# A change to a kernel

A Trainium2 kernel in raw Bass. Each change is traced through the code before it is run; then its result is given, and at the end why.

## The inputs

From the reference program:

~~~python
kernel_name = 'mk_adaln_ffn_d2_seqx_r8_23f270'
~~~

The reference program's inputs, by name, type and shape:

~~~text
x: float32 [2, 512, 128]
cond_1024: float32 [2, 128]
mask_Bx1x1xS_ff0: float32 [2, 1, 1, 512]
L0_cond_c_attn_w: float32 [128, 384]
L0_cond_c_attn_b: float32 [384]
L0_cond_c_proj_w: float32 [128, 128]
L0_cond_c_proj_b: float32 [128]
L0_cond_uk_w: float32 [128, 128]
L0_cond_uk_b: float32 [128]
L0_cond_uv_w: float32 [128, 128]
L0_cond_uv_b: float32 [128]
L0_ffn_expert_tokens: float32 [8, 128]
L0_ffn_W1: float32 [8, 128, 512]
L0_ffn_b1: float32 [8, 512]
L0_ffn_W2: float32 [8, 512, 512]
L0_ffn_b2: float32 [8, 512]
L0_ffn_W3: float32 [8, 512, 128]
L0_ffn_b3: float32 [8, 128]
L1_cond_weight: float32 [1, 128, 128, 1]
L1_ffn_gate_w: float32 [128, 8]
L1_ffn_c_fc: float32 [8, 128, 512]
L1_ffn_fc_bias: float32 [8, 1, 512]
L1_ffn_c_proj: float32 [8, 512, 128]
L1_ffn_proj_bias: float32 [8, 1, 128]
~~~

## The kernel

This version passes the check below. Parts that the changes do not touch are left out, as marked.

~~~python
from contextlib import ExitStack
import concourse.bass as bass
from concourse import mybir
ALU = mybir.AluOpType
ACT = mybir.ActivationFunctionType
F32 = mybir.dt.float32
BF16 = mybir.dt.bfloat16
F16 = mybir.dt.float16
I32 = mybir.dt.int32
U32 = mybir.dt.uint32
AX_X = mybir.AxisListType.X
P = 128
B, S, D = 2, 512, 128
R = S // P
# ... lines 15 to 18 left out
E = 8
HID = 512
HC = HID // P
# ... lines 22 to 31 left out
NB = (2 * B * S + E * (P - 1)) // P
CAP = int(1.25 * B * S * 2 / E)
CT = -(-CAP // P)
# ... lines 35 to 44 left out
LEAD, UNROLL = 3, 4
LOOPS = (NB - LEAD - 4) // UNROLL
REST = LEAD + LOOPS * UNROLL
# ... lines 48 to 63 left out
def build(nc, x, cond, mask, attn_w, attn_b, proj_w, proj_b, uk_w, uk_b, uv_w, uv_b,
          et, W1, b1, W2, b2, W3, b3, l1w, gate_w, c_fc, fc_b, c_proj, pr_b, out):
    ctx = ExitStack()
    with ctx:
# ... lines 68 to 74 left out
        x0_d = dram("x0_slots", (E * SLOTS0, 2 * D + 2), F16)
        x1_d = dram("x1_slots", (DUMP1 + P, D + 1), F32)
        y0_d = dram("y0_rows", (FREE1, D), F32)
        y1_d = dram("y1_rows", (FREE1 + E * CT * P, D), F32)
        def sb(name, shape, dt=F32, stack=ctx):
            return stack.enter_context(nc.sbuf_tensor(name, shape, dt))
        w2_sb = [[sb(f"w2_sb{k}{q}", [P, E * HID], F16) for q in range(2)] for k in range(HC)]
        zeros = w2_sb[HC - 1][0]
        w1_sb = [[sb(f"w1_sb{m}{q}", [P, E * P], F16) for q in range(2)] for m in range(HC)]
        w_ring = [sb(f"w_ring{n}", [P, E, P]) for n in range(W_RING)]
        x_sb = sb("x_sb", [P, B, R, D])
        sent = sb("sent", [P, B, 2, R, D + 1])
        ident = sb("ident", [P, P])
        identh = sb("identh", [P, P], F16)
# ... lines 89 to 93 left out
        gate_sb = sb("gate_sb", [P, E])
        wc_sb = sb("wc_sb", [P, B, P])
        wcT_sb = sb("wcT_sb", [P, B, P])
        iota_e = sb("iota_e", [P, R, E])
        base0 = sb("base0", [P, E])
# ... lines 99 to 104 stand in the diff
        is_free = sb("is_free", [P, CT])
        top_v = sb("top_v", [P, B, R, 8])
        top_i = sb("top_i", [P, B, R, 8], U32)
        top_f = sb("top_f", [P, B, R, 8])
        oh = sb("oh", [P, 2, B, R, E])
        ohsum = sb("ohsum", [P, B, R, E])
        cnt = sb("cnt", [P, 2, B, E])
        cntb = sb("cntb", [P, 2, B, E], BF16)
        rank = sb("rank", [P, 2, B, R, E])
        pick = sb("pick", [P, 2, B, R, E])
        slot_f = sb("slot_f", [P, 2, B, R])
        rank_f = sb("rank_f", [P, 2, B, R])
        keep = sb("keep", [P, 2, B, R])
        slot0 = sb("slot0", [P, 2, B, R], I32)
        slot1 = sb("slot1", [P, 2, B, R], I32)
# ... lines 120 to 177 left out
        b3_sb = sb("b3_sb", [P, E * D])
        fc_sb = sb("fc_sb", [P, E, HID])
        cp_sb = sb("cp_sb", [P, E, HC, D])
        prb_sb = sb("prb_sb", [P, E, D])
        back = sb("back", [P, 2, B, R, D])
# ... lines 183 to 185 left out
        xcT = sb("xcT", [P, B, R, P])
# ... lines 187 to 200 left out
        (x_in, rows_in, wqkv_in, uk_in, cond_in, mask_in, misc_in, b3_in, w_hi, w_lo, l1w_in,
         zero_out) = sems(
            "x_in rows_in wqkv_in uk_in cond_in mask_in misc_in b3_in w_hi w_lo l1w_in "
            "zero_out")
        w_in = [sem(f"w_in{n}") for n in range(W_RING)]
        pool_step, dve_step, act_step, ident_ready, consts, zeroed = sems(
            "pool_step dve_step act_step ident_ready consts zeroed")
# ... lines 208 to 215 left out
        a_done, a_used, m_parts, s_done, exp_done, pv_done, o_ready, cnt_ready, slot_ready, tab_ready = sems(
            "a_done a_used m_parts s_done exp_done pv_done o_ready cnt_ready slot_ready tab_ready")
        qka_in = [sem(f"qka_in{n}") for n in range(2)]
        qkb_in = [sem(f"qkb_in{n}") for n in range(2)]
        sent0, tx_done, xgT_ready, mm1_done, gelu1_done, h1_ready, mm2_done, gelu2_done, h2_ready, \
            mm3_done, y_ready = sems(
                "sent0 tx_done xgT_ready mm1_done gelu1_done h1_ready mm2_done gelu2_done h2_ready "
                "mm3_done y_ready")
        hi1_ready, hi2_ready, z_copied, tz_done = sems("hi1_ready hi2_ready z_copied tz_done")
# ... lines 225 to 233 stand in the diff
        tg_in = [sem(f"tg_in{n}") for n in range(2)]
        z_out = [sem(f"z_out{n}") for n in range(2)]
        back1_in = [sem(f"back1_in{n}") for n in range(B)]
        def stepper(eng, stepped):
            steps = 0
            def step(ins):
                nonlocal steps
                steps += 1
                ins.then_inc(stepped, 1)
                eng.wait_ge(stepped, steps)
# ... lines 244 to 254 left out
        def b_pieces():
            out = [[] for _ in range(groups + 1)]
            for c in range(groups * KC + 1):
                n, kc = divmod(c, KC)
# ... lines 259 to 261 left out
                if c:
                    out[n] += [("pv", *divmod(c - 1, KC))]
            out[groups - 1] += out.pop()
            return out
        def tail(b):
            out = [("on", b, 0), ("on", b, 1), ("onT", b, 0), ("on", b, 2), ("onT", b, 1), ("on", b, 3),
                   ("onT", b, 2), ("onT", b, 3)]
            return out + [("aT", b), ("route", b), ("a", b), ("count", b)]
        def merged(one, two):
            at = sorted([((i + 0.5) / len(one), 0, p) for i, p in enumerate(one)]
                        + [((i + 0.5) / len(two), 1, p) for i, p in enumerate(two)], key=lambda q: q[:2])
# ... lines 273 to 275 left out
        for n in range(groups + LAG):
            first = a_pieces(n) if n < groups + 1 else []
            if n == groups - 1:
                first = first + tail(0)
            schedule += merged(first, by_group[n - LAG] if n >= LAG else [])
        schedule += tail(1) + [("total",)]
        a_order = [p for p in schedule if p[0] not in ("s", "pv")]
        a_at = {p: i for i, p in enumerate(a_order)}
        pair = [ctx.enter_context(nc.psum_tensor(f"pair{n}", [P, 2, 512], F32)) for n in range(2)]
# ... lines 285 to 290 stand in the diff
            return n * (NU + 1) + k
        def p_index(n, k):
            return n * NU + k - 1
        def chunk_of(w):
            n, k = divmod(w, NU)
# ... lines 296 to 300 left out
        def table(eng, row, first, n):
            _, values = nc.values_load_multi_w_load_instructions(
                tab[0:1, row, bass.ds(first, n)], engines=[eng], min_val=0,
                max_val=(E - 1) if row == 0 else E * SLOTS0 - P,
                skip_runtime_bounds_check_because="the table's values are clamped when it is made")
            return values
        def w_tile(n):
            cols_of = lambda c: slice(c * P, (c + 1) * P)
            by_expert = lambda t, at: t[:, :].rearrange("p (e n) -> p e n", e=E)[:, :, at]
            if n < HC * HC:
                k, m = divmod(n, HC)
# ... lines 312 to 320 left out
        def _(sp):
            sp.dma_start(x_sb[:, :, :, :], x.rearrange("b (p r) d -> p b r d", r=R)).then_inc(x_in, 16)
            for at_row, n, src in (
# ... lines 324 to 332 left out
                sp.dma_start(rows_sb[at_row:at_row + n, :], src).then_inc(rows_in, 16)
            def store_parts(b):
                for i in range(2):
                    n = 2 * b + i
                    sp.wait_ge(parts_ready, n + 1)
# ... lines 338 to 342 left out
            sp.wait_ge(consts, 1)
# ... lines 344 to 350 left out
            sp.wait_ge(mask_ready, 1)
# ... lines 352 to 356 left out
            def rows_stored(b):
                sp.wait_ge(rows_out[2 * b], 16 * len(Q_PART))
                sp.wait_ge(rows_out[2 * b + 1], 16 * len(K_PART))
                sp.wait_ge(krest_out[b], 16 * 6)
            def load_a(n):
                b, g = divmod(n, NG)
                if n >= 2:
                    sp.wait_ge(a_done, a_at[("score", n - 2, KC - 1, G // 2 - 1)] + 1)
                sp.dma_start(qa[:, n % 2], q_rows_d[b][:, g * G:(g + 1) * G, :]).then_inc(qka_in[n % 2], 16)
                sp.dma_start(ka[:, n % 2], k_rows_d[b][0:MAX_ROW, g * G:(g + 1) * G, :]
                             ).then_inc(qka_in[n % 2], 16)
            def load_b(n):
                b, g = divmod(n, NG)
                if n >= 2:
                    sp.wait_ge(s_done, s_index(n - 1, 0))
                sp.dma_start(qb[0:MAX_ROW, n % 2], q_rows_d[b][:, g * G:(g + 1) * G, :]
                             ).then_inc(qkb_in[n % 2], 16)
                sp.dma_start(kb[:, n % 2], k_rows_d[b][:, g * G:(g + 1) * G, :]).then_inc(qkb_in[n % 2], 16)
                sp.wait_ge(a_used, a_at[("maxT", n)] + 1)
                for m in range(3):
                    sp.dma_start(qb[MAX_ROW + m:MAX_ROW + m + 1, n % 2], mrow[m * G:(m + 1) * G, n % 2, :]
# ... lines 378 to 384 left out
            sp.wait_ge(a_done, 1)
            sp.wait_ge(a_used, 1)
# ... lines 387 to 390 left out
            def load_block(j, c, first):
                i, s, _ = block_of(j, c)
                if later(i, 2):
                    sp.wait_ge(xgT_ready, i - 1)
                sp.dma_start(xg[:, s], x0_d[bass.ds(first, P), :]
                             ).then_inc(xg_in[s], 16)
            def collect(src, signals):
                by_token = src[1:FREE1].rearrange("(k b p r) d -> k b p r d", k=2, b=B, r=R)
# ... lines 399 to 404 stand in the diff
            first = table(mybir.EngineType.SP, 1, 0, LEAD)
            for i in range(LEAD):
                load_block(0, i, first[i])
            with sp.Fori(0, LOOPS) as j:
                first = table(mybir.EngineType.SP, 1, UNROLL * j + LEAD, UNROLL)
                for n in range(UNROLL):
                    load_block(j, LEAD + n, first[n])
            first = table(mybir.EngineType.SP, 1, REST, NB - REST)
            for i in range(REST, NB):
                load_block(0, i, first[i - REST])
            for s in range(2):
                sp.wait_ge(y_out[s], 16 * ((NB - s + 1) // 2))
            collect(y0_d, back_in)
            def load_expert(e):
                if e >= 2:
                    sp.wait_ge(tgT_ready, e - 1)
                whole = e * CAP + (CT - 1) * P
                sp.dma_start(tg[:, e % 2, 0:CT - 1], x1_d[e * CAP:whole, :]
                             .rearrange("(c p) d -> p c d", p=P)).then_inc(tg_in[e % 2], 16)
                sp.dma_start(tg[0:LAST, e % 2, CT - 1], x1_d[whole:whole + LAST, :]
                             ).then_inc(tg_in[e % 2], 16)
            sp.wait_ge(sent1, 16 * B * R * 2)
            for e in range(E):
                load_expert(e)
            for s in range(2):
                sp.wait_ge(z_out[s], 16 * CT * (E // 2))
            collect(y1_d, back1_in)
            for b in range(B):
                sp.wait_ge(r_ready, R * (b + 1))
                sp.dma_start(out[b].rearrange("(p r) d -> p r d", r=R), x_sb[:, b]).then_inc(out_sent, 16)
            sp.wait_ge(out_sent, 16 * B)
        @block.gpsimd
        def _(pool):
            step = stepper(pool, pool_step)
            step(pool.memset(ident[:, :], 0.0))
            pool.affine_select(out=ident[:, :], in_=ident[:, :], compare_op=ALU.not_equal, fill=1.0, base=0,
                               pattern=[[-1, P]], channel_multiplier=1).then_inc(ident_ready, 1)
            for t, v in ((identb, 0.0), (identh, 0.0), (causal_a, 0.0), (causal_b, 0.0), (tri, 1.0),
                         (onesb, 1.0), (hmask, 1.0)):
                last = pool.memset(t[:, :], v)
# ... lines 445 to 474 left out
            for b in range(B):
                for k in range(2):
                    pool.iota(sent[:, b, k].bitcast(I32)[:, :, D], [[1, R]], base=1 + (k * B + b) * S,
                              channel_multiplier=R)
            pool.iota(free_row[:, :, :], [[CT * P, E], [P, CT]], base=FREE1, channel_multiplier=1, **any_f)
            pool.iota(dump[:, :], [[0, 1]], base=DUMP1, channel_multiplier=1, **any_f).then_inc(consts, 1)
# ... lines 481 to 489 left out
            x0_clear = x0_d.rearrange("(n p w) c -> n p w c", p=P, w=CLEAR_ROWS)
            x1_clear = x1_d[0:DUMP1].rearrange("(p w) d -> p w d", p=P)
            y1_clear = y1_d[1:FREE1].rearrange("(p w) d -> p w d", p=P)
            def zero_rows(n, width):
                return zeros[:, 0:width].rearrange("p (o c) -> p o c", o=1).broadcast_to([P, n, width])
            clears = [(x0_clear[n], zero_rows(CLEAR_ROWS, 2 * D + 2)) for n in range(N_CLEAR - 2)]
            clears += [(x1_clear, zero_rows(DUMP1 // P, 2 * D + 2).bitcast(F32)),
                       (y1_clear, zero_rows(2 * B * S // P, 2 * D).bitcast(F32))]
            for n in range(W_TILES - W_RING):
# ... lines 499 to 534 stand in the diff
                    k = P if c < CT - 1 else LAST
                    pool.indirect_dma_start(
                        y1_d, bass.IndirectOffsetOnAxis(ap=id1[0:k, e % 4, c:c + 1], axis=0),
                        z_sb[0:k, e % 2, c, :], None).then_inc(z_out[e % 2], 16)
        @block.scalar
        def _(act):
# ... lines 541 to 543 left out
            act.dma_start(vb_bc[:, :], attn_b[2 * D:3 * D].partition_broadcast(P)).then_inc(misc_in, 16)
            act.dma_start(lw_sb, l1w.rearrange("a o i c -> (a o) (i c)")).then_inc(cond_in, 16)
            for b in range(B):
                act.dma_start(cond_bc[:, b, :], cond[b].partition_broadcast(P)).then_inc(cond_in, 16)
            act.dma_start(mask_sb[:, :], mask.rearrange("b i j s -> (b i j) s")).then_inc(mask_in, 16)
            act.dma_start(proj_sb[:, :], proj_w).then_inc(misc_in, 16)
            act.dma_start(projb_bc[:, :], proj_b.partition_broadcast(P)).then_inc(misc_in, 16)
            act.dma_start(gate_sb[:, :], gate_w).then_inc(misc_in, 16)
            act.wait_ge(var_ready, 1)
            act.activation(nrm[:, :, 2], nrm[:, :, 1], ACT.Sqrt).then_inc(sqrt_ready, 1)
            for n in range(2 * B):
                b, i = divmod(n, 2)
# ... lines 556 to 558 left out
                act.copy(part[:, n, 0, 0:w], src).then_inc(hi_ready, 1)
                act.wait_ge(mid_ready, n + 1)
                act.copy(part[:, n, 1, 0:w], res[:, i, 0:w]).then_inc(act_step, 1)
            def high_part(n):
                act.wait_ge(w_in[n % W_RING], 16 * (n // W_RING + 1))
                if n == (HC - 1) * HC:
# ... lines 565 to 570 stand in the diff
                    continue
                _, n, k = piece
                v = s_index(n, k)
                if v in high_at:
                    high_part(high_at.index(v))
                act.wait_ge(s_done, v + 1)
                if k == 0:
                    if n >= 2:
                        act.wait_ge(pv_done, (n - 2) * KC + 1)
                    act.activation(pimg[:, n % 2, :], bank(4 + v % 3), ACT.Exp).then_inc(exp_done, 1)
# ... lines 581 to 586 left out
                act.activation(p_ring[:, w % P_RING, 0:width], bank(4 + v % 3)[:, 0:width], ACT.Exp
                               ).then_inc(exp_done, 1)
            act.wait_ge(pv_done, groups * KC)
            act.wait_ge(a_done, a_at[("on", B - 1, R - 1)] + 1)
            for n in range(W_EARLY, W_TILES):
                high_part(n)
            def hidden_units(i, e, got, to, bias_row, done):
                for c in range(HC):
                    ins = act.activation(to[:, c * P:(c + 1) * P], got[:, c * P:(c + 1) * P], ACT.Gelu,
                                         bias=cols[:, bass.ds(e * HC + (bias_row + c), 1)], scale=DOWN)
# ... lines 597 to 602 left out
                hidden_units(i, e, bank(1 + s), h32[:, 0], ROW_B1, gelu1_done)
            def gelu2(j, c, e):
                i, s, _ = block_of(j, c)
                act.wait_ge(tz_done, i + 1)
# ... lines 607 to 612 stand in the diff
            gelu1(0, 0, of[0])
            gelu1(0, 1, of[1])
            for i in range(LEAD):
# ... lines 616 to 621 left out
                    gelu2(j, LEAD + n, of[n])
            of = table(mybir.EngineType.Activation, 0, REST, NB - REST)
            for i in range(REST, NB):
# ... lines 625 to 630 stand in the diff
                for c in range(HC):
                    act.wait_ge(fc_done, e * HC + c + 1)
                    if e >= 2 and c == 0:
                        act.wait_ge(z_done, e - 1)
                    act.activation(hT[:, e % 2, c, :], bank(2 + c % 2)[:, 0:CAP], ACT.Gelu,
# ... lines 636 to 638 left out
        def _(pe):
            mm, tr = pe.matmul, pe.transpose
            pe.wait_ge(ident_ready, 1)
            pe.wait_ge(x_in, 16)
            for b in range(B):
                for r in range(R):
                    ins = tr(bank(b)[:, r * P:(r + 1) * P], x_sb[:, b, r, :], ident[:, :])
# ... lines 646 to 648 left out
            tr(bank(2)[:, 0:N_ROWS], rows_sb[0:N_ROWS, :], ident[0:N_ROWS, 0:N_ROWS])
            tr(bank(2)[:, P:2 * P], uk_sb, ident[:, :])
            tr(bank(2)[:, 2 * P:3 * P], uv_sb, ident[:, :]).then_inc(cols_done, 1)
            pe.wait_ge(xT_ready, 1)
            pe.wait_ge(wqkv_in, 16)
            mm(bank(4), wqkv[:, 0:D], xT[:, 0, :], start=True, stop=True).then_inc(qkv_done, 1)
            mm(bank(5), wqkv[:, D:2 * D], xT[:, 0, :], start=True, stop=True).then_inc(qkv_done, 1)
# ... lines 656 to 660 left out
            mm(bank(6), wqkv[:, 0:D], xT[:, 1, :], start=True, stop=True).then_inc(qkv_done, 1)
            mm(bank(7), wqkv[:, D:2 * D], xT[:, 1, :], start=True, stop=True).then_inc(qkv_done, 1)
# ... lines 663 to 693 left out
            def score(n, t, hp):
# ... lines 695 to 697 left out
                for i in range(2):
                    j = 2 * hp + i
                    to = a_bank(("score", n, t, hp))[:, i, :]
# ... lines 701 to 704 left out
            def second_scores(n, k):
                v = s_index(n, k)
                to = bank(4 + v % 3)
# ... lines 708 to 742 left out
            for piece in schedule:
# ... lines 744 to 750 left out
                if a_at[piece] >= 2:
                    pe.wait_ge(a_used, a_at[piece] - 1)
                to = a_bank(piece)[:, 0, :]
                if kind == "score":
                    ins = score(*arg)
                elif kind == "maxT":
                    pe.wait_ge(m_parts, arg[0] + 1)
                    to = to.bitcast(BF16)
# ... lines 759 to 766 left out
                elif kind == "onT":
                    b, r = arg
                    pe.wait_ge(a_used, a_at[("on", b, r)] + 1)
                    ins = tr(to[:, 0:P], on_sb[:, r % 2].rearrange("p h d -> p (h d)"), ident[:, :])
                elif kind == "aT":
                    b, = arg
                    pe.wait_ge(misc_in, 64)
                    pe.wait_ge(a_used, a_at[("onT", b, R - 1)] + 1)
# ... lines 775 to 780 left out
                elif kind == "route":
                    b, = arg
                    pe.wait_ge(a_used, a_at[("aT", b)] + 1)
# ... lines 784 to 795 left out
                ins.then_inc(a_done, 1)
            def transpose_x(j, c):
# ... lines 798 to 801 left out
                to = bank(0).bitcast(F16)
# ... lines 803 to 845 left out
            pe.wait_ge(a_used, len(a_order))
# ... lines 847 to 871 left out
            for i in range(REST, NB):
                second_layer(0, i, of[i + 1 - REST])
                if i + 2 < NB:
                    first_layer(0, i + 2, of[i + 3 - REST])
                if i + 3 < NB:
                    transpose_x(0, i + 3)
# ... lines 878 to 906 stand in the diff
                    pe.wait_ge(tgT_ready, e - 1)
                for c in range(CT):
                    k = P if c < CT - 1 else LAST
                    ins = tr(bank(e % 2)[:, c * P:c * P + k], tg[0:k, e % 2, c, 0:D], ident[0:k, 0:k])
                ins.then_inc(tt_done, 1)
            def hidden(e):
                pe.wait_ge(tgT_ready, e + 1)
                for c in range(HC):
# ... lines 915 to 917 left out
                    mm(bank(2 + c % 2)[:, 0:CAP], fc_sb[:, e, c * P:(c + 1) * P], tgT[:, e % 2, :],
                       start=True, stop=True).then_inc(fc_done, 1)
            def project(e):
# ... lines 921 to 923 left out
                for t in range(CT):
                    k = P if t < CT - 1 else LAST
                    for c in range(HC):
# ... lines 927 to 933 stand in the diff
            for e in range(E):
                if e + 1 < E:
                    hidden(e + 1)
# ... lines 937 to 940 left out
        def _(dve):
            step = stepper(dve, dve_step)
            tt, ts, copy = dve.tensor_tensor, dve.tensor_scalar, dve.tensor_copy
# ... lines 944 to 946 left out
            for b in range(B):
                step(dve.scalar_tensor_tensor(out=wc_sb[:, b, :], in0=lw_sb, scalar=float(D) ** -0.5,
                                              in1=cond_bc[:, b, :], op0=ALU.mult, op1=ALU.mult))
                step(dve.tensor_tensor_reduce(out=sq_sb, in0=wc_sb[:, b, :], in1=wc_sb[:, b, :], scale=1.0,
                                              scalar=0.0, op0=ALU.mult, op1=ALU.add,
                                              accum_out=nrm[:, b, 0:1]))
            ts(nrm[:, :, 1], nrm[:, :, 0], 1e-8, None, ALU.add).then_inc(var_ready, 1)
            dve.wait_ge(mask_in, 16)
            step(copy(mpart[:, 0, :], mask_sb[:, :]))
            step(tt(mres[:, :], mask_sb[:, :], mpart[:, 0, :], ALU.subtract))
            step(copy(mpart[:, 1, :], mres[:, :]))
            tt(mpart[:, 2, :], mres[:, :], mpart[:, 1, :], ALU.subtract).then_inc(mask_ready, 1)
# ... lines 959 to 965 left out
            copy(uvT, bank(2)[:, 2 * P:3 * P]).then_inc(cols_ready, 1)
# ... lines 967 to 976 left out
            def residue(n):
# ... lines 978 to 981 left out
                tt(res[:, i, 0:w], src, part[:, n, 0, 0:w], ALU.subtract).then_inc(mid_ready, 1)
# ... lines 983 to 1001 left out
            ts(vplace, place, vimg[:, 0:1], None, ALU.mult).then_inc(vplace_ready, 1)
# ... lines 1003 to 1005 left out
            for b in range(B):
                dve.wait_ge(v_done, b + 1)
                tt(v_sb[:, b, :, :, 0:HD], bank(b).rearrange("p (k h d) -> p k h d", k=KC, h=H),
                   vb_bc[:, :].rearrange("p (o h d) -> p o h d", o=1, h=H).broadcast_to([P, KC, H, HD]),
                   ALU.add).then_inc(v_ready, 1)
# ... lines 1011 to 1013 left out
            ts(vplace, place, vimg[:, 1:2], None, ALU.mult).then_inc(vplace_ready, 1)
# ... lines 1015 to 1034 left out
            copy(wcT_sb[:, :, :].rearrange("p b i -> p (b i)"), bank(3)[:, 0:B * P]).then_inc(wcT_ready, 1)
            dve.wait_ge(simg_ready, 1)
            def low_part(n):
                dve.wait_ge(w_hi, n + 1)
                _, (hi, lo) = w_tile(n)
                dve.scalar_tensor_tensor(out=lo, in0=w_ring[n % W_RING][:, :, :], scalar=W_UP, in1=hi,
                                         op0=ALU.mult, op1=ALU.subtract).then_inc(w_lo, 1)
            def maxima(n, first, last):
                b, g = divmod(n, NG)
                mine = slice(g * G, (g + 1) * G)
                if first == 0:
                    dve.wait_ge(a_used, a_at[("score", n, KC - 1, G // 2 - 1)] + 1)
                    if n:
                        dve.wait_ge(a_done, a_at[("maxT", n - 1)] + 1)
                for at_step in range(first, last):
# ... lines 1050 to 1059 left out
                    else:
                        tt(mp[:, :, 2, :], mr[:, :, :], mp[:, :, 1, :], ALU.subtract).then_inc(m_parts, 1)
# ... lines 1062 to 1073 left out
            for piece in schedule:
# ... lines 1075 to 1079 left out
                if kind == "pv":
                    n, kc = arg
                    if kc == KC - 1:
                        dve.wait_ge(pv_done, (n + 1) * KC)
                        if n >= O_RING:
                            dve.wait_ge(a_done, a_at[("on", (n - O_RING) // NG, R - 1)] + 1)
                        copy(o_sb[:, n % O_RING, :], bank(7)).then_inc(o_ready, 1)
                    continue
                dve.wait_ge(a_done, a_at[piece] + 1)
                got = a_bank(piece)
                flat = got[:, 0, :]
                if kind == "score":
                    n, t, hp = arg
                    b, g = divmod(n, NG)
                    dve.tensor_reduce(mA[:, b, t, g * G + 2 * hp:g * G + 2 * hp + 2],
                                      got[:, :, 0:(t + 1) * P], AX_X, ALU.max).then_inc(a_used, 1)
# ... lines 1096 to 1099 left out
                elif kind == "maxT":
# ... lines 1101 to 1103 left out
                    copy(mrow[:, n % 2, :], flat.bitcast(BF16)[0:3 * G, 0:S]).then_inc(a_used, 1)
                elif kind == "on":
                    b, r = arg
                    view = flat.rearrange("p (h c) -> p h c", c=32)
                    dve.wait_ge(a_used, a_at[piece])
                    step(dve.reciprocal(rden[:, :], view[:, :, HD]))
                    tt(on_sb[:, r % 2], view[:, :, 0:HD],
                       rden[:, :].rearrange("p (h o) -> p h o", o=1).broadcast_to([P, H, HD]), ALU.mult
                       ).then_inc(a_used, 1)
                elif kind == "onT":
                    b, r = arg
                    copy(onT[:, r, :], flat[:, 0:P]).then_inc(a_used, 1)
                elif kind == "aT":
                    b, = arg
                    ts(aT[:, :, :].rearrange("p r q -> p (r q)"), flat, cols[:, ROW_PROJ:ROW_PROJ + 1], None,
                       ALU.add).then_inc(a_used, 1)
                elif kind == "a":
                    b, = arg
                    tt(a_sb[:, :, :], flat.rearrange("p (r d) -> p r d", r=R),
                       projb_bc[:, :].rearrange("p (o d) -> p o d", o=1).broadcast_to([P, R, D]), ALU.add
                       ).then_inc(a_used, 1)
                    dve.wait_ge(a_used, a_at[piece] + 1)
# ... lines 1126 to 1130 left out
                elif kind == "route":
                    b, = arg
                    copy(lg[:, b].rearrange("p r e -> p (r e)"), flat[:, 0:R * E]).then_inc(a_used, 1)
                    dve.wait_ge(a_used, a_at[piece] + 1)
# ... lines 1135 to 1138 left out
                    copy(cntb[:, 0, b, :], cnt[:, 0, b, :]).then_inc(cnt_ready, 1)
                elif kind == "count":
                    b, = arg
                    tt(rank[:, 0, b, 0, :], flat[:, 0:E], base0[:, :], ALU.add).then_inc(a_used, 1)
                    dve.wait_ge(a_used, a_at[piece] + 1)
# ... lines 1144 to 1149 left out
                    copy(slot0[:, :, b, :], slot_f[:, :, b, :]).then_inc(slot_ready, 1)
                else:
                    tot = flat[0:1, 0:E]
                    tt(nbge[:, :, :], tcut[:, :, :],
                       tot.rearrange("p (e o) -> p e o", o=1).broadcast_to([1, E, SLOTS0 // P]), ALU.is_lt
                       ).then_inc(a_used, 1)
                    dve.wait_ge(a_used, a_at[piece] + 1)
# ... lines 1157 to 1180 left out
            def copy_z(j, c):
# ... lines 1182 to 1185 left out
                copy(z32[:, :], bank(3)).then_inc(z_copied, 1)
            def split_1(j, c):
# ... lines 1188 to 1191 left out
                ts(h1[:, s, 0, :], h32[:, 0], IN_UP, None, ALU.mult).then_inc(hi1_ready, 1)
                dve.wait_ge(hi1_ready, i + 1)
                dve.scalar_tensor_tensor(out=h1[:, s, 1, :], in0=h32[:, 0], scalar=IN_UP, in1=h1[:, s, 0, :],
                                         op0=ALU.mult, op1=ALU.subtract).then_inc(h1_ready, 1)
            def split_2(j, c):
# ... lines 1197 to 1200 left out
                ts(h2[:, s, 0, :], h32[:, 1], IN_UP, None, ALU.mult).then_inc(hi2_ready, 1)
                dve.wait_ge(hi2_ready, i + 1)
                dve.scalar_tensor_tensor(out=h2[:, s, 1, :], in0=h32[:, 1], scalar=IN_UP, in1=h2[:, s, 0, :],
                                         op0=ALU.mult, op1=ALU.subtract).then_inc(h2_ready, 1)
# ... lines 1205 to 1217 left out
            dve.wait_ge(b3_in, 16)
# ... lines 1219 to 1240 left out
            for i in range(REST, NB):
                copy_z(0, i)
                if i + 3 < NB:
                    copy_x(0, i + 3)
                if i + 2 < NB:
                    split_1(0, i + 2)
# ... lines 1247 to 1298 stand in the diff
            def copy_t(e):
                dve.wait_ge(tt_done, e + 1)
                if e >= 2:
# ... lines 1302 to 1305 left out
                step(ts(is_free[:, :], ids[:, :, D], 0.0, None, ALU.is_equal))
                step(tt(is_free[:, :], is_free[:, :], free_row[:, e, :], ALU.mult))
                tt(id1[:, e % 4, :], is_free[:, :], ids[:, :, D], ALU.add)
                copy(tgT[:, e % 2, :], bank(e % 2)[:, 0:CAP]).then_inc(tgT_ready, 1)
            def add_bias(e):
                dve.wait_ge(z_done, e + 1)
                if e >= 2:
                    dve.wait_ge(z_out[e % 2], 16 * CT * (e // 2))
                got = bank(4 + e % 2)
                tt(z_sb[:, e % 2, 0:CT - 1, :], got[:, 0:(CT - 1) * D].rearrange("p (c d) -> p c d", d=D),
# ... lines 1316 to 1322 stand in the diff
                if e + 2 < E:
                    copy_t(e + 2)
                add_bias(e)
            for q in range(B * R):
                b, r = divmod(q, R)
                if r == 0:
                    dve.wait_ge(back1_in[b], 32)
                step(dve.scalar_tensor_tensor(out=x_sb[:, b, r, :], in0=back[:, 0, b, r, :],
                                              scalar=p_sb[:, 0, b, r:r + 1], in1=x_sb[:, b, r, :],
                                              op0=ALU.mult, op1=ALU.add))
                dve.scalar_tensor_tensor(out=x_sb[:, b, r, :], in0=back[:, 1, b, r, :],
                                         scalar=p_sb[:, 1, b, r:r + 1], in1=x_sb[:, b, r, :],
                                         op0=ALU.mult, op1=ALU.add).then_inc(r_ready, 1)
# ... lines 1336 to 1358 left out
~~~

## The check

Each version is built for the chip and then run in the instruction-level simulator with its race detector on. The run must end, and the outputs must be finite and agree with the reference within bounds. A version can fail by a data race, a semaphore race, a deadlock, NaN or inf, wrong values, a read of memory that it has not written, or a refusal by the build. The simulator fills memory that was never written with NaN and refuses most reads of bytes that still belong to an earlier tile.

## Change 1, to the kernel above

~~~diff
--- before.py
+++ after.py
@@ -99,6 +99,7 @@
         base1 = sb("base1", [P, E])
         tcut = sb("tcut", [1, E, SLOTS0 // P])
         bidx = sb("bidx", [1, NB, E])
+        warm = sb("warm", [P, 2])
         dump = sb("dump", [P, 1])
         lg = sb("lg", [P, B, R, E])
         free_row = sb("free_row", [P, E, CT])
@@ -225,9 +226,9 @@
         xg_in = [sem(f"xg_in{n}") for n in range(2)]
         y_out = [sem(f"y_out{n}") for n in range(2)]
         back_in = [sem(f"back_in{n}") for n in range(B)]
-        x1_ready, xc_done, xc_ready, lg_done, lg_ready, cnt1_ready, rank1_done, slot1_ready, dl_ready, \
+        x1_ready, xc_done, xc_ready, xcT_done, xcT_ready, lg_done, cnt1_ready, rank1_done, slot1_ready, dl_ready, \
             th_ready, sent1 = sems(
-                "x1_ready xc_done xc_ready lg_done lg_ready cnt1_ready rank1_done slot1_ready dl_ready "
+                "x1_ready xc_done xc_ready xcT_done xcT_ready lg_done cnt1_ready rank1_done slot1_ready dl_ready "
                 "th_ready sent1")
         tt_done, tgT_ready, fc_done, hT_ready, z_done, z_ready, r_ready, out_sent = sems(
             "tt_done tgT_ready fc_done hT_ready z_done z_ready r_ready out_sent")
@@ -285,6 +286,7 @@
         single = [ctx.enter_context(nc.psum_tensor(f"bank{n}", [P, 512], F32)) for n in range(4, 8)]
         def bank(n):
             return pair[n // 2][:, n % 2, :] if n < 4 else single[n - 4][:, :]
+        XC_BANKS = ((0, 1), (4, 5))
         def a_bank(piece):
             return pair[a_at[piece] % 2]
         def s_index(n, k):
@@ -399,6 +401,8 @@
                 for b in range(B):
                     for k in range(2):
                         sp.dma_start(back[:, k, b], by_token[k, b]).then_inc(signals[b], 16)
+            sp.wait_ge(a_done, a_at[("on", B - 1, R - 1)] + 1)
+            sp.dma_start(b3_sb[:, :], b3.rearrange("e d -> (e d)").partition_broadcast(P)).then_inc(b3_in, 16)
             sp.wait_ge(tab_ready, 1)
             sp.wait_ge(a_used, len(a_order))
             sp.wait_ge(sent0, 16 * B * R * 2)
@@ -499,36 +503,40 @@
                 load_weights(n + W_RING)
                 if n < len(clears):
                     pool.dma_start(*clears[n]).then_inc(zero_out, 16)
-            def dispatch(b, slots, dst, signal):
+            def dispatch(b, k, slots, dst, signal):
                 for r in range(R):
-                    for k in range(2):
-                        row = sent[:, b, k, r, :]
-                        pool.indirect_dma_start(
-                            dst, bass.IndirectOffsetOnAxis(ap=slots[:, k, b, r:r + 1], axis=0),
-                            row.bitcast(F16) if dst is x0_d else row, None).then_inc(signal, 16)
+                    row = sent[:, b, k, r, :]
+                    pool.indirect_dma_start(
+                        dst, bass.IndirectOffsetOnAxis(ap=slots[:, k, b, r:r + 1], axis=0),
+                        row.bitcast(F16) if dst is x0_d else row, None).then_inc(signal, 16)
             pool.wait_ge(zero_out, 16 * N_CLEAR)
             pool.wait_ge(slot_ready, 1)
-            dispatch(0, slot0, x0_d, sent0)
+            for k in range(2):
+                dispatch(0, k, slot0, x0_d, sent0)
             pool.wait_ge(slot_ready, 2)
-            pool.dma_start(b3_sb[:, :], b3.rearrange("e d -> (e d)").partition_broadcast(P)
-                           ).then_inc(b3_in, 16)
-            dispatch(1, slot0, x0_d, sent0)
-            pool.wait_ge(a_used, len(a_order))
-            pool.dma_start(fc_sb[:, :, :], c_fc.rearrange("e p n -> p e n")).then_inc(l1w_in, 16)
-            pool.dma_start(cp_sb[:, :, :, :], c_proj.rearrange("e (c p) n -> p e c n", p=P)
-                           ).then_inc(l1w_in, 16)
-            pool.dma_start(prb_sb[:, :, :].rearrange("p e d -> p (e d)"),
-                           pr_b.rearrange("e o d -> (e o d)").partition_broadcast(P)).then_inc(l1w_in, 16)
+            for k in range(2):
+                dispatch(1, k, slot0, x0_d, sent0)
             for i in range(NB):
+                if i < E // 2:
+                    two = slice(2 * i, 2 * i + 2)
+                    pool.dma_start(fc_sb[:, two, :], c_fc[two].rearrange("e p n -> p e n")).then_inc(l1w_in, 16)
+                    pool.dma_start(cp_sb[:, two], c_proj[two].rearrange("e (c p) n -> p e c n", p=P)
+                                   ).then_inc(l1w_in, 16)
+                if i == E // 2:
+                    pool.dma_start(prb_sb[:, :, :].rearrange("p e d -> p (e d)"),
+                                   pr_b.rearrange("e o d -> (e o d)").partition_broadcast(P)
+                                   ).then_inc(l1w_in, 16)
                 if i:
                     pool.wait_ge(y_out[(i - 1) % 2], 16 * ((i - 1) // 2 + 1))
                 pool.wait_ge(y_ready, i + 1)
                 pool.indirect_dma_start(
                     y0_d, bass.IndirectOffsetOnAxis(ap=id_now[:, i % 2:i % 2 + 1], axis=0),
                     y_sb[:, i % 2, :], None).then_inc(y_out[i % 2], 16)
-            pool.wait_ge(slot1_ready, 1)
-            for b in range(B):
-                dispatch(b, slot1, x1_d, sent1)
+            for n in range(2 * B):
+                k, b = divmod(n, B)
+                if n < 2:
+                    pool.wait_ge(slot1_ready, n + 1)
+                dispatch(b, k, slot1, x1_d, sent1)
             for e in range(E):
                 pool.wait_ge(z_ready, e + 1)
                 for c in range(CT):
@@ -565,6 +573,8 @@
                     act.wait_ge(zero_out, 16 * N_CLEAR)
                 act.activation(w_tile(n)[1][0], w_ring[n % W_RING][:, :, :], ACT.Copy, scale=W_UP
                                ).then_inc(w_hi, 1)
+            act.wait_ge(ident_ready, 1)
+            act.activation(warm[:, 0:1], ident[:, 0:1], ACT.Exp)
             act.wait_ge(parts_ready, 2 * B)
             for piece in schedule:
                 if piece[0] != "s":
@@ -607,6 +617,7 @@
                 if later(i, 1):
                     act.wait_ge(h2_ready, i)
                 hidden_units(i, e, bank(4), h32[:, 1], ROW_B2, gelu2_done)
+            act.activation(warm[:, 1:2], ident[:, 0:1], ACT.Gelu)
             act.wait_ge(tab_ready, 1)
             act.wait_ge(a_used, len(a_order))
             of = table(mybir.EngineType.Activation, 0, 0, LEAD + 2)
@@ -625,6 +636,9 @@
                 if i + 2 < NB:
                     gelu1(0, i + 2, of[i + 2 - REST])
                 gelu2(0, i, of[i - REST])
+            for b in range(B):
+                act.wait_ge(xcT_done, b + 1)
+                act.copy(xcT[:, b].rearrange("p r n -> p (r n)"), bank(XC_BANKS[b][1])).then_inc(xcT_ready, 1)
             act.wait_ge(dl_ready, 1)
             act.activation(th[:, :, :], dl[:, :, :], ACT.Tanh, scale=0.5).then_inc(th_ready, 1)
             for e in range(E):
@@ -878,29 +892,35 @@
                 transpose_z(0, i)
                 third_layer(0, i - 1, of[i - REST])
             third_layer(0, NB - 1, of[NB - REST])
-            for q in range(B * R):
-                b, r = divmod(q, R)
-                pe.wait_ge(x1_ready, q + 1)
-                if q >= 2:
-                    pe.wait_ge(xc_ready, q - 1)
-                mm(bank(q % 2)[:, 0:D], wcT_sb[:, b, :], x_sb[:, b, r, :], start=True, stop=True)
-                mm(bank(q % 2)[:, D:2 * D], x_sb[:, b, r, :], wcT_sb[:, b, :], start=True, stop=True
-                   ).then_inc(xc_done, 1)
-                if q:
-                    pe.wait_ge(xc_ready, q)
-                    ins = mm(bank(2)[:, (q - 1) * E:q * E], xcT[:, (q - 1) // R, (q - 1) % R, :],
-                             gate_sb[:, :], start=True, stop=True)
-            pe.wait_ge(xc_ready, B * R)
-            mm(bank(2)[:, (B * R - 1) * E:B * R * E], xcT[:, B - 1, R - 1, :], gate_sb[:, :], start=True,
-               stop=True).then_inc(lg_done, 1)
-            pe.wait_ge(cnt1_ready, 1)
+            def logits(b):
+                pe.wait_ge(xcT_ready, b + 1)
+                for r in range(R):
+                    ins = mm(bank(2 + b)[:, r * E:(r + 1) * E], xcT[:, b, r, :], gate_sb[:, :], start=True,
+                             stop=True)
+                ins.then_inc(lg_done, 1)
+            for b in range(B):
+                for r in range(R):
+                    pe.wait_ge(x1_ready, b * R + r + 1)
+                    ins = mm(bank(XC_BANKS[b][1])[:, r * D:(r + 1) * D], x_sb[:, b, r, :], wcT_sb[:, b, :],
+                             start=True, stop=True)
+                ins.then_inc(xcT_done, 1)
+                if b:
+                    logits(b - 1)
+                for r in range(R):
+                    ins = mm(bank(XC_BANKS[b][0])[:, r * D:(r + 1) * D], wcT_sb[:, b, :], x_sb[:, b, r, :],
+                             start=True, stop=True)
+                ins.then_inc(xc_done, 1)
+            logits(B - 1)
             c1 = cntb[:, :, :, :].rearrange("p k b e -> p (k b) e")
             for n in range(2 * B):
-                to = bank(3)[:, n * E:(n + 1) * E]
+                if n < 2:
+                    pe.wait_ge(cnt1_ready, n + 1)
+                to = bank(6 if n == 0 else 7)[:, n * E:(n + 1) * E]
                 ins = mm(to, tri[:, :], c1[:, n, :], start=True, stop=(n == 0))
                 for before in range(n):
                     ins = mm(to, onesb[:, :], c1[:, before, :], start=False, stop=(before == n - 1))
-            ins.then_inc(rank1_done, 1)
+                if n in (0, 2 * B - 1):
+                    ins.then_inc(rank1_done, 1)
             def transpose_t(e):
                 pe.wait_ge(tg_in[e % 2], 32 * (e // 2 + 1))
                 if e >= 2:
@@ -927,7 +947,7 @@
                         ins = mm(bank(4 + e % 2)[0:k, t * P:t * P + D], hT[:, e % 2, c, t * P:t * P + k],
                                  cp_sb[:, e, c, :], start=(c == 0), stop=(c == HC - 1))
                 ins.then_inc(z_done, 1)
-            pe.wait_ge(l1w_in, 48)
+            pe.wait_ge(l1w_in, 16 * (E + 1))
             transpose_t(0)
             hidden(0)
             transpose_t(1)
@@ -1247,52 +1267,56 @@
                 result(0, i - 1, of[i - REST])
                 split_2(0, i)
             result(0, NB - 1, of[NB - REST])
-            def copy_xc(q):
-                b, r = divmod(q, R)
-                dve.wait_ge(xc_done, q + 1)
-                copy(sent[:, b, :, r, 0:D],
-                     bank(q % 2)[:, 0:D].rearrange("p (o d) -> p o d", o=1).broadcast_to([P, 2, D]))
-                copy(xcT[:, b, r, :], bank(q % 2)[:, D:2 * D]).then_inc(xc_ready, 1)
-            for q in range(B * R):
-                b, r = divmod(q, R)
-                if r == 0:
-                    dve.wait_ge(back_in[b], 32)
-                    step(tt(back[:, 0, b], back[:, 0, b], back[:, 1, b], ALU.add))
-                dve.scalar_tensor_tensor(out=x_sb[:, b, r, :], in0=back[:, 0, b, r, :], scalar=0.5,
-                                         in1=x_sb[:, b, r, :], op0=ALU.mult, op1=ALU.add
-                                         ).then_inc(x1_ready, 1)
-                if q:
-                    copy_xc(q - 1)
-            copy_xc(B * R - 1)
+            for b in range(B):
+                dve.wait_ge(back_in[b], 32)
+                step(tt(back[:, 0, b], back[:, 0, b], back[:, 1, b], ALU.add))
+                for r in range(R):
+                    dve.scalar_tensor_tensor(out=x_sb[:, b, r, :], in0=back[:, 0, b, r, :], scalar=0.5,
+                                             in1=x_sb[:, b, r, :], op0=ALU.mult, op1=ALU.add
+                                             ).then_inc(x1_ready, 1)
             dve.memset(tg[:, :, CT - 1, :], 0.0)
-            dve.wait_ge(lg_done, 1)
-            step(copy(lg[:, :, :, :].rearrange("p b r e -> p (b r e)"), bank(2)[:, 0:B * R * E]))
-            for b in range(B):
+            def copy_xc(b):
+                dve.wait_ge(xc_done, b + 1)
+                for k in range(2):
+                    ins = copy(sent[:, b, k, :, 0:D], bank(XC_BANKS[b][0]).rearrange("p (r d) -> p r d", d=D))
+                ins.then_inc(xc_ready, 1)
+            def choices(b):
+                dve.wait_ge(lg_done, b + 1)
+                step(copy(lg[:, b].rearrange("p r e -> p (r e)"), bank(2 + b)[:, 0:R * E]))
                 choose(b)
-            step(dve.tensor_reduce(cnt[:, :, :, :].rearrange("p k b e -> p (k b) e"),
-                                   oh[:, :, :, :, :].rearrange("p k b r e -> p (k b) e r"), AX_X, ALU.add))
-            copy(cntb[:, :, :, :], cnt[:, :, :, :]).then_inc(cnt1_ready, 1)
+                step(dve.tensor_reduce(cnt[:, :, b, :], oh[:, :, b].rearrange("p k r e -> p k e r"), AX_X,
+                                       ALU.add))
+                copy(cntb[:, :, b, :], cnt[:, :, b, :]).then_inc(cnt1_ready, 1)
+            def slots(first, last, got):
+                n = last - first
+                sets = "p k b r e -> p (k b) r e"
+                rank_s = rank[:, :, :, :, :].rearrange(sets)[:, first:last]
+                oh_s = oh[:, :, :, :, :].rearrange(sets)[:, first:last]
+                step(copy(rank_s[:, :, 0, :], got.rearrange("p (q e) -> p q e", e=E)))
+                for r in range(1, R):
+                    step(tt(rank_s[:, :, r, :], rank_s[:, :, r - 1, :], oh_s[:, :, r - 1, :], ALU.add))
+                flat4 = lambda t: t.rearrange("p q r e -> p (q r) e")
+                flat3 = lambda t: t[:, :, :, :].rearrange("p k b r -> p (k b r)")[:, first * R:last * R]
+                pick_f = flat4(pick[:, :, :, :, :].rearrange(sets)[:, first:last])
+                step(tt(pick_f, flat4(oh_s), flat4(rank_s), ALU.mult))
+                step(dve.tensor_reduce(flat3(rank_f), pick_f, AX_X, ALU.add))
+                ts(flat3(keep), flat3(rank_f), float(CAP), None, ALU.is_lt)
+                step(tt(pick_f, flat4(oh_s), base1[:, :].rearrange("p (o e) -> p o e", o=1).broadcast_to(
+                    [P, n * R, E]), ALU.mult))
+                step(dve.tensor_reduce(flat3(slot_f), pick_f, AX_X, ALU.add))
+                step(tt(flat3(slot_f), flat3(slot_f), flat3(rank_f), ALU.add))
+                step(dve.scalar_tensor_tensor(out=flat3(slot_f), in0=flat3(slot_f), scalar=dump[:, 0:1],
+                                              in1=flat3(keep), op0=ALU.subtract, op1=ALU.mult))
+                ts(flat3(slot1), flat3(slot_f), dump[:, 0:1], None, ALU.add).then_inc(slot1_ready, 1)
+            choices(0)
+            copy_xc(0)
+            dve.wait_ge(rank1_done, 1)
+            slots(0, 1, bank(6)[:, 0:E])
+            choices(1)
+            copy_xc(1)
+            dve.wait_ge(rank1_done, 2)
+            slots(1, 2 * B, bank(7)[:, E:2 * B * E])
             tt(dl[:, :, :], top_v[:, :, :, 0], top_v[:, :, :, 1], ALU.subtract).then_inc(dl_ready, 1)
-            dve.wait_ge(rank1_done, 1)
-            by_kb = rank[:, :, :, :, :].rearrange("p k b r e -> p (k b) r e")
-            oh_kb = oh[:, :, :, :, :].rearrange("p k b r e -> p (k b) r e")
-            step(copy(by_kb[:, :, 0, :], bank(3)[:, 0:2 * B * E].rearrange("p (q e) -> p q e", e=E)))
-            for r in range(1, R):
-                step(tt(by_kb[:, :, r, :], by_kb[:, :, r - 1, :], oh_kb[:, :, r - 1, :], ALU.add))
-            whole = [P, 2 * B * R, E]
-            oh_f = oh[:, :, :, :, :].rearrange("p k b r e -> p (k b r) e")
-            pick_f = pick[:, :, :, :, :].rearrange("p k b r e -> p (k b r) e")
-            flat3 = lambda t: t[:, :, :, :].rearrange("p k b r -> p (k b r)")
-            step(tt(pick_f, oh_f, rank[:, :, :, :, :].rearrange("p k b r e -> p (k b r) e"), ALU.mult))
-            step(dve.tensor_reduce(flat3(rank_f), pick_f, AX_X, ALU.add))
-            step(tt(pick_f, oh_f, base1[:, :].rearrange("p (o e) -> p o e", o=1).broadcast_to(whole),
-                    ALU.mult))
-            step(dve.tensor_reduce(flat3(slot_f), pick_f, AX_X, ALU.add))
-            step(ts(flat3(keep), flat3(rank_f), float(CAP), None, ALU.is_lt))
-            step(tt(flat3(slot_f), flat3(slot_f), flat3(rank_f), ALU.add))
-            step(ts(flat3(slot_f), flat3(slot_f), dump[:, 0:1], None, ALU.subtract))
-            step(tt(flat3(slot_f), flat3(slot_f), flat3(keep), ALU.mult))
-            ts(flat3(slot1), flat3(slot_f), dump[:, 0:1], None, ALU.add).then_inc(slot1_ready, 1)
             dve.wait_ge(th_ready, 1)
             ts(p_sb[:, 0], th[:, :, :], 0.5, 0.5, ALU.mult, ALU.add)
             step(ts(p_sb[:, 1], th[:, :, :], -0.5, 0.5, ALU.mult, ALU.add))
@@ -1316,7 +1340,7 @@
                    prb_sb[:, e:e + 1, :].broadcast_to([P, CT - 1, D]), ALU.add)
                 tt(z_sb[0:LAST, e % 2, CT - 1, :], got[0:LAST, (CT - 1) * D:CT * D], prb_sb[0:LAST, e, :],
                    ALU.add).then_inc(z_ready, 1)
-            dve.wait_ge(l1w_in, 48)
+            dve.wait_ge(l1w_in, 16 * (E + 1))
             copy_t(0)
             copy_t(1)
             for e in range(E):
~~~

### Trace

1. Hunks in order.
- `warm` [P, 2] is added, 8 data bytes per partition.
- Semaphores: `lg_ready` goes, `xcT_done` and `xcT_ready` come.
- `XC_BANKS = ((0, 1), (4, 5))`.
- SP takes over the `b3_sb` load, gated on `a_done`.
- Pool: `dispatch` takes `k`; `fc_sb`/`cp_sb` load in pairs and `prb_sb` at i = 4, without the `a_used` wait; the `slot1` dispatches run k-major.
- ACT: two activations into `warm`, and copies of banks 1 and 5 to `xcT`.
- PE: xc and xcT per batch, logits in banks 2 and 3, ranks in banks 6 and 7, `l1w_in` target 16 * (E + 1).
- DVE: all `x1` first, then `choices`, `copy_xc` and `slots` per part.

2. Names. The left side has x1_ready, xc_done, xc_ready, xcT_done, xcT_ready, lg_done, cnt1_ready, rank1_done, slot1_ready, dl_ready, th_ready and sent1, which is 12. The string has the same 12 in the same order. The old `lg_ready` has no printed user.

3. `warm`. ACT waits `ident_ready` 1, set by the `affine_select` that finishes `ident`. The Exp writes column 0 and the later Gelu writes column 1. Nothing reads `warm`, and no later printed line writes `ident`. Both operands are SBUF, legal for ACT.

4. The `b3_sb` load. Old gate: `slot_ready` 2 on Pool. New gate: `a_done` at ("on", 1, 3) on SP. Can SP block something needed for that count? PE reaches the last "on" using row loads that SP issued earlier, so no cycle appears. DVE waits `b3_in` 16, and one DMA gives 16. Does `b3_sb` share bytes with a buffer still used by "onT", "aT" or "a" of batch 1? `sb` takes a `stack` argument, so reuse is possible, but lines 120 to 177 are left out. The printed lines show no overlap; this stays a residual risk.

5. `fc_sb`, `cp_sb`, `prb_sb`. Old gate: `a_used` at len(a_order). New gate: `slot_ready` 2, raised by DVE at the end of ("count", 1). By then DVE has waited `a_done` for every earlier piece, and PE consumed the exponentials and loads that those needed. Only ("total",) lies between the gates. Its printed operands are `tcut`, `nbge` and PSUM, none named in the moved loads. No conflict is shown.

6. The count. NB = (2048 + 8*127)//128 = 23. Trips i = 0..3 issue two DMAs each, slices 0:2, 2:4, 4:6 and 6:8; i = 4 issues one. The total is 9 * 16 = 144, and both waits ask 16 * 9. Only the full sum is waited for, so completion order among them does not matter. Shapes: `cp_sb[:, two]` is [P, 2, HC, D] and its source is "p e c n" with two experts. At i = 0 the loads precede `y_ready` 1, so nothing waits backwards.

7. DVE head. For b = 0, 1: `back_in[b]` 32, a stepped add, four `x1_ready` increments; final value 8. `back_in` follows both `y_out` totals, so all 23 blocks are finished. Could ACT still read bank 1, 2 or 4 from the block loop? The y results depend on h1 and h2, hence on gelu1 and gelu2 output, and the last y reached DRAM before `x1_ready` 1. PE's new writes wait for that. The `tg` memset also comes after it, and the SP loads of `tg` wait for `sent1`.

8. PE and ACT, b = 0. PE waits `x1_ready` 1..4 and writes bank 1 columns r*128; four slices fill 512 fp32, one bank. It increments `xcT_done` to 1, then writes bank 0 and gives `xc_done` 1. ACT reads only bank 1 after `xcT_done` 1. b = 1: bank 5 after `x1_ready` 5..8, `xcT_done` 2, then `logits(0)` waits `xcT_ready` 1 and writes bank 2, then bank 4, `xc_done` 2, and `logits(1)` writes bank 3. Is any bank held by two engines? DVE reads bank 2 after `lg_done` 1, bank 0 after `xc_done` 1, bank 3 after `lg_done` 2 and bank 4 after `xc_done` 2; PE has left each by then. Different banks may be accessed together, as the Trainium skill's PSUM page states.

9. Does the operand order keep the values? `wcT_sb` stationary with `x_sb` moving gives xc, and the swap gives xcT, as in the removed lines. `xcT[:, b, r, :]` receives columns r*128..r*128+127. Each slice is a single start/stop matmul, so clearing bits elsewhere in its bank loses no data.

10. Choices. `oh[:, :, b]` is [P, 2, R, E], viewed "p k e r" and reduced to [P, 2, E], matching `cnt[:, :, b, :]`. `cnt1_ready` becomes 1, then 2. `choose` is left out but was already called per batch, and both its inputs and the reduction after it are placed as before.

11. Ranks. c1 index n = 2k + b. n = 0 needs batch 0 only: `cnt1_ready` 1, bank 6 columns 0:8, `rank1_done` 1. n = 1 waits `cnt1_ready` 2 and uses bank 7 columns 8:16; n = 3 ends at column 32 and gives `rank1_done` 2. Groups in bank 7 run one after another, so a start never clears an open group. Could DVE read bank 6 while PE writes bank 7? They are separate banks. `slots(1, 4, bank(7)[:, E:2 * B * E])` takes 24 columns as 3 sets of 8, matching n = 1..3.

12. Cycle test. DVE order is choices(0), copy_xc(0), wait `rank1_done` 1, slots(0, 1), choices(1). PE reaches the rank for n = 0 only after `logits(1)`, which needs ACT's second copy and `x1_ready` 8. Neither needs DVE beyond the head. PE then waits `cnt1_ready` 2, after DVE has been released by `rank1_done` 1. ACT copies `xcT` before waiting `dl_ready`. Every wait has a producer ahead.

13. `slots` arithmetic. keep = rank < CAP; slot = base + rank; then (slot - dump) * keep, then + dump, as before. `keep` is written by a `ts` without step. Is it read too soon? Four stepped instructions follow before the `scalar_tensor_tensor`. The Trainium skill calls the VectorE queue strict FIFO, so the waits that `step` puts after these later instructions cover the `ts` too, and this closes. `pick_f` is rewritten only after its stepped reduction. The views cover 4 columns in the first call and 12 in the second, disjoint.

14. Dispatch. n = 0 is (k 0, b 0) after `slot1_ready` 1, which DVE raises after copy_xc(0) and slots(0, 1). n = 1 is (0, 1) after 2, behind copy_xc(1) and all slots; n = 2, 3 follow. DVE writes `sent[:, 1]` and columns 4..15 of `slot1` while DMAs read `sent[:, 0, 0]` and columns 0..3. `sent1` sums to 16 * 16, the value SP waits for.

15. Reuse afterwards. `transpose_t(0)` writes bank 0 after `tg_in`, behind `sent1`, `slot1_ready` 2 and so copy_xc(1). Banks 2 to 4 have the same cover; banks 1 and 5 have PE's own `xcT_ready` 1 and 2 waits. The final writes to `x_sb` by DVE come after `xc_done` 2, when PE's reads are over.

16. Weighing. No printed line yields a fault. The riskiest new accesses are the loads moved earlier: `fc_sb` and its fellows close by `pool.wait_ge(slot_ready, 2)`, while `b3_sb` rests on the `a_done` wait and an unseen layout. If it failed, a data race on reused bytes would be likeliest; a pass is forecast.

Verdict before the run: it passes the check (chance of passing: 80 in 100).

### Result

The version passed the check.

## Why change 1 passed

A near version failed with a data race:

~~~text
PsumBankConflict: PSUM bank conflict (core 0): Activation READ(pair0) and the earlier DVE READ(pair0) both use PSUM bank 0, partitions 0-31, and nothing orders them: the earlier instruction is DVE instruction #514 and engine Activation is only synchronized with DVE instructions through #504.
Prior Instruction I-5652 : DVE TensorCopy out=[dt.float32@sent_set+516:[[2064, 128], [129, 2], [1, 128]]] in=[dt.float32@pair0_set:[[1024, 128], [1, 256]]]  update:S[xc_ready]++1
Current Instruction I-1848 : ACT TensorCopy wait:S[xc_done]>=1 out=[dt.float32@xcT_set:[[1024, 128], [1, 256]]] in=[dt.float32@pair0_set+256:[[1024, 128], [1, 256]]]  update:S[xcT_ready]++1
~~~

From that version to this one:

~~~diff
--- before.py
+++ after.py
@@ -227,7 +227,7 @@
         y_out = [sem(f"y_out{n}") for n in range(2)]
         back_in = [sem(f"back_in{n}") for n in range(B)]
-        x1_ready, xc_done, xc_ready, xcT_ready, lg_done, cnt1_ready, rank1_done, slot1_ready, dl_ready, \
+        x1_ready, xc_done, xc_ready, xcT_done, xcT_ready, lg_done, cnt1_ready, rank1_done, slot1_ready, dl_ready, \
             th_ready, sent1 = sems(
-                "x1_ready xc_done xc_ready xcT_ready lg_done cnt1_ready rank1_done slot1_ready dl_ready "
+                "x1_ready xc_done xc_ready xcT_done xcT_ready lg_done cnt1_ready rank1_done slot1_ready dl_ready "
                 "th_ready sent1")
         tt_done, tgT_ready, fc_done, hT_ready, z_done, z_ready, r_ready, out_sent = sems(
@@ -287,5 +287,5 @@
         def bank(n):
             return pair[n // 2][:, n % 2, :] if n < 4 else single[n - 4][:, :]
-        XC_BANKS = (0, 1, 4, 5)
+        XC_BANKS = ((0, 1), (4, 5))
         def a_bank(piece):
             return pair[a_at[piece] % 2]
@@ -637,9 +637,7 @@
                     gelu1(0, i + 2, of[i + 2 - REST])
                 gelu2(0, i, of[i - REST])
-            for w in range(B * R // 2):
-                b, r = divmod(2 * w, R)
-                act.wait_ge(xc_done, w + 1)
-                act.copy(xcT[:, b, r:r + 2, :].rearrange("p r n -> p (r n)"),
-                         bank(XC_BANKS[w])[:, 2 * D:4 * D]).then_inc(xcT_ready, 1)
+            for b in range(B):
+                act.wait_ge(xcT_done, b + 1)
+                act.copy(xcT[:, b].rearrange("p r n -> p (r n)"), bank(XC_BANKS[b][1])).then_inc(xcT_ready, 1)
             act.wait_ge(dl_ready, 1)
             act.activation(th[:, :, :], dl[:, :, :], ACT.Tanh, scale=0.5).then_inc(th_ready, 1)
@@ -896,21 +894,22 @@
             third_layer(0, NB - 1, of[NB - REST])
             def logits(b):
+                pe.wait_ge(xcT_ready, b + 1)
                 for r in range(R):
-                    pe.wait_ge(xcT_ready, b * (R // 2) + r // 2 + 1)
                     ins = mm(bank(2 + b)[:, r * E:(r + 1) * E], xcT[:, b, r, :], gate_sb[:, :], start=True,
                              stop=True)
                 ins.then_inc(lg_done, 1)
-            for w in range(B * R // 2):
-                b, r = divmod(2 * w, R)
-                pe.wait_ge(x1_ready, 2 * w + 2)
-                to = bank(XC_BANKS[w])
-                for i in range(2):
-                    mm(to[:, i * D:(i + 1) * D], wcT_sb[:, b, :], x_sb[:, b, r + i, :], start=True, stop=True)
-                    ins = mm(to[:, (2 + i) * D:(3 + i) * D], x_sb[:, b, r + i, :], wcT_sb[:, b, :],
+            for b in range(B):
+                for r in range(R):
+                    pe.wait_ge(x1_ready, b * R + r + 1)
+                    ins = mm(bank(XC_BANKS[b][1])[:, r * D:(r + 1) * D], x_sb[:, b, r, :], wcT_sb[:, b, :],
+                             start=True, stop=True)
+                ins.then_inc(xcT_done, 1)
+                if b:
+                    logits(b - 1)
+                for r in range(R):
+                    ins = mm(bank(XC_BANKS[b][0])[:, r * D:(r + 1) * D], wcT_sb[:, b, :], x_sb[:, b, r, :],
                              start=True, stop=True)
                 ins.then_inc(xc_done, 1)
-                if w == R // 2:
-                    logits(0)
-            logits(1)
+            logits(B - 1)
             c1 = cntb[:, :, :, :].rearrange("p k b e -> p (k b) e")
             for n in range(2 * B):
@@ -1277,10 +1276,8 @@
                                              ).then_inc(x1_ready, 1)
             dve.memset(tg[:, :, CT - 1, :], 0.0)
-            def copy_xc(w):
-                b, r = divmod(2 * w, R)
-                dve.wait_ge(xc_done, w + 1)
-                got = bank(XC_BANKS[w])[:, 0:2 * D].rearrange("p (r d) -> p r d", d=D)
+            def copy_xc(b):
+                dve.wait_ge(xc_done, b + 1)
                 for k in range(2):
-                    ins = copy(sent[:, b, k, r:r + 2, 0:D], got)
+                    ins = copy(sent[:, b, k, :, 0:D], bank(XC_BANKS[b][0]).rearrange("p (r d) -> p r d", d=D))
                 ins.then_inc(xc_ready, 1)
             def choices(b):
@@ -1312,12 +1309,10 @@
                                               in1=flat3(keep), op0=ALU.subtract, op1=ALU.mult))
                 ts(flat3(slot1), flat3(slot_f), dump[:, 0:1], None, ALU.add).then_inc(slot1_ready, 1)
+            choices(0)
             copy_xc(0)
-            copy_xc(1)
-            choices(0)
             dve.wait_ge(rank1_done, 1)
             slots(0, 1, bank(6)[:, 0:E])
-            copy_xc(2)
-            copy_xc(3)
             choices(1)
+            copy_xc(1)
             dve.wait_ge(rank1_done, 2)
             slots(1, 2 * B, bank(7)[:, E:2 * B * E])
~~~

The place most at risk is the hand-over of xc and xcT to two readers. DVE copies xc to `sent` and ACT copies xcT to `xcT`. `XC_BANKS = ((0, 1), (4, 5))` keeps them in separate banks. Within a batch they are also ordered: DVE runs `choices(b)` before `copy_xc(b)`, its `lg_done` wait needs PE's `logits(b)`, and that waits for ACT's `xcT_ready`. PE writes xcT to bank 1 or 5 and xc to bank 0 or 4. ACT reads only `bank(XC_BANKS[b][1])` after `xcT_done`, and DVE reads only `bank(XC_BANKS[b][0])` after `xc_done`.

The near version put both products in one bank: columns 0 to 255 for DVE, 256 to 511 for ACT, both released by the same `xc_done`. It also ran `copy_xc(0)` and `copy_xc(1)` before `choices(0)`, so no semaphore ordered DVE's reads against ACT's. Its message names that pair. DVE I-5652 reads `pair0` into `sent+516`, which is `sent[:, 0, 1, 0:2, 0:D]`. ACT I-1848 reads `pair0_set+256` into `xcT`, waiting only for `xc_done>=1`.

The rule is that two engines may not access one PSUM bank in the same partitions unordered, even when both read and the columns differ. The message states it, and the PSUM skill page agrees: ScalarE-read with VectorE-read on one bank and quadrant raised the error on trn2. The logits and ranks also have banks of their own, 2, 3, 6 and 7, read after `lg_done` or `rank1_done`.

The trace in hindsight. The forecast was right. Step 8 decided it: it gave ACT banks 1 and 5, DVE banks 0 and 4, and found each released by PE before its reader starts.

Step 13 miscounts: "Four stepped instructions follow before the `scalar_tensor_tensor`". Three do: the `tt` into `pick_f`, the `tensor_reduce` into `slot_f` and the `tt` adding `rank_f`. The closure of `keep` stands with three.

Step 10 says that the inputs of `choose` and the reduction after it "are placed as before". They are not: the old code copied `lg` once for both batches and reduced once after both calls, while `choices(b)` does both per batch. The values are the same, since each batch uses its own slices.

Step 4 left the layout of `b3_sb` open because lines were left out. Step 5 leaned on operands of the total piece that are partly left out, and step 10 on the left-out `choose`. The pass shows that the check found no conflict there; it settles nothing about the chip.

To carry over. When a change splits the evacuation of matmul results between ScalarE and VectorE, list the PSUM bank each copy reads. Two unordered reads of one bank and quadrant by two engines conflict even at disjoint columns.
